# A change to a kernel

A Trainium2 kernel in raw Bass. Each change is traced through the code before it is run; then its result is given, and at the end why.

## The inputs

From the reference program:

~~~python
kernel_name = 'mk_cond_seq_d2_seqx_r4_9a159a'
~~~

The reference program's inputs, by name, type and shape:

~~~text
x: float32 [64, 64, 256]
cond_1024: float32 [64, 256]
mask_BxS_bf0: bool [64, 64]
L0_cond_Wqkv: float32 [256, 768]
L0_cond_Wproj: float32 [256, 256]
L0_cond_bproj: float32 [256]
L0_cond_W1: float32 [256, 1024]
L0_cond_b1: float32 [1024]
L0_cond_W2: float32 [1024, 256]
L0_cond_b2: float32 [256]
L0_cond_g1: float32 [256]
L0_cond_be1: float32 [256]
L0_cond_g2: float32 [256]
L0_cond_be2: float32 [256]
L0_cond_Wada: float32 [256, 1536]
L0_cond_bada: float32 [1536]
L1_cond_w_adaln1: float32 [512, 256]
L1_cond_b_adaln1: float32 [512]
L1_cond_w_adaln2: float32 [512, 256]
L1_cond_b_adaln2: float32 [512]
L1_cond_wq: float32 [256, 256]
L1_cond_bq: float32 [256]
L1_cond_wk: float32 [256, 256]
L1_cond_bk: float32 [256]
L1_cond_wv: float32 [256, 256]
L1_cond_bv: float32 [256]
L1_cond_wo: float32 [256, 256]
L1_cond_bo: float32 [256]
L1_cond_w1: float32 [1024, 256]
L1_cond_b1: float32 [1024]
L1_cond_w2: float32 [256, 1024]
L1_cond_b2: float32 [256]
~~~

## The kernel

This version passes the check below. Parts that the changes do not touch are left out, as marked.

~~~python
from contextlib import ExitStack
import numpy as np
import concourse.bass as bass
from concourse import mybir
F32 = mybir.dt.float32
F32R = mybir.dt.float32r
BF16 = mybir.dt.bfloat16
U8 = mybir.dt.uint8
ALU = mybir.AluOpType
ACT = mybir.ActivationFunctionType
AX = mybir.AxisListType
P = 128
NSEQ, S, D = 64, 64, 256
H, HD = 16, 16
MLP = 1024
BS = 8
NB = NSEQ // BS
BT = BS * S
NT = BT // P
KT = D // P
MC = MLP // P
PAIRS = P // (2 * HD)
PP = H // 4
VW = 4 * HD + 2
# ... lines 25 to 29 left out
COLS = {}
# ... lines 31 to 36 left out
ROWS = ("bproj_0", "bproj_1", "b2_0", "b2_1", "bada_gt_a", "bada_gt_m")
class Step:
    def __init__(self, attn, mlp, nxt, before_attn=None, before_mlp=None, late=False):
        self.attn, self.mlp, self.nxt = attn, mlp, nxt
        self.before_attn, self.before_mlp, self.late = before_attn, before_mlp, late
def even_step(i):
    return Step((2 * i - 1, 0, i), (2 * i - 2, 1, i - 2), (2 * i, 1, i - 1), (1, i - 2), (0, i - 1))
def odd_step(i, last=False):
    nxt = (2 * i + 1, 1, i) if last else (2 * i + 1, 0, i + 1)
# ... lines 46 to 48 left out
    step(Step((1, 0, 1), (0, 0, 0), (2, 1, 0), (0, 0), None, late=True))
# ... lines 50 to 57 left out
def wait(eng, sem, value):
    if isinstance(value, int) and value <= 0:
        return
    eng.wait_ge(sem, value)
def build(nc, a, out):
    with ExitStack() as ctx:
        def sb(name, shape, dt=F32):
            return ctx.enter_context(nc.sbuf_tensor(name, shape, dt))
        def sem(name):
            return ctx.enter_context(nc.semaphore(name))
        def sems(name):
            return [sem(f"{name}_l0"), sem(f"{name}_l1")]
        ident = sb("ident", [P, P])
# ... lines 71 to 73 left out
        rows = sb("rows", [P, len(ROWS), D])
        wqkv = [[sb(f"wqkv{l}_{part}", [P, KT, 3 * D], F32R) for part in ("hi", "lo")] for l in range(2)]
        wproj = [sb(f"wproj{l}", [P, KT, D]) for l in range(2)]
        w1 = [[sb(f"w1_{l}_{part}", [P, KT, MLP], F32R) for part in ("hi", "lo")] for l in range(2)]
        w2 = [sb(f"w2_{l}", [P, MC, D]) for l in range(2)]
        mod_mul = sb("mod_mul", [P, 2, 2, KT, NSEQ])
        mod_add = sb("mod_add", [P, 2, 2, KT, NSEQ])
        carrier = sb("carrier", [P, 1])
        gelu_carrier = sb("gelu_carrier", [P, 1])
        bk_par = sb("bk_par", [P, 2])
# ... lines 84 to 89 stand in the diff
        x_attn = [sb(f"x_attn{l}", [P, NT, D]) for l in range(2)]
        xn = sb("xn", [P, NT, D])
        xm = [sb(f"xm_{part}", [P, KT, BT], F32R) for part in ("hi", "lo")]
        gate_bias = sb("gate_bias", [P, 2, D])
        gate_a = sb("gate_a", [P, NT, D])
# ... lines 95 to 98 left out
        qexp = sb("qexp", [P, KT, BS, PAIRS, S])
        kpar = sb("kpar", [P, KT, 2, BT])
        vals = sb("vals", [P, BS, PP, VW])
# ... lines 102 to 110 left out
        gate_m = sb("gate_m", [P, NT, D])
# ... lines 112 to 115 left out
        hid = sb("hid", [P, MC, BT])
        gated_m = sb("gated_m", [P, 2, D])
        tmp_mod = sb("tmp_mod", [P, 2, BT])
        wada = hid[:, 0:6, :].rearrange("p a b -> p (a b)").rearrange("p (k n) -> p k n", k=KT)
        wad1 = probsT[:, :, :].rearrange("p k n -> p (k n)").rearrange("p (k n) -> p k n", k=KT)
        wad2 = attnT[:, :, :].rearrange("p k n -> p (k n)").rearrange("p (k n) -> p k n", k=KT)
        stage_wqkv = [[x_in[1][:, :, :].rearrange("p t d -> p (t d)")[:, 0:3 * D], x_attn[1][:, :, :].rearrange("p t d -> p (t d)")[:, 0:3 * D]],
                      [hid[:, 4:7, :].rearrange("p a b -> p (a b)")[:, k * 3 * D:(k + 1) * 3 * D] for k in range(KT)]]
        stage_w1 = [[hid[:, 2 * k:2 * k + 2, :].rearrange("p a b -> p (a b)") for k in range(KT)],
# ... lines 125 to 127 left out
        def attn_to(l, b):
            return x_attn[0 if isinstance(b, int) and b == NB - 1 else l]
        def mlp_to(l, b):
            return x_in[1] if l == 0 else attn_to(l, b)
        bank_s = [ctx.enter_context(nc.psum_tensor(f"bank_s{i}", [P, 512], F32)) for i in range(2)]
        bank_t = [ctx.enter_context(nc.psum_tensor(f"bank_t{i}", [P, 512], F32)) for i in range(2)]
        bank_o = [ctx.enter_context(nc.psum_tensor(f"bank_o{i}", [P, 512], F32)) for i in range(2)]
        bank_l = [ctx.enter_context(nc.psum_tensor(f"bank_l{i}", [P, 512], F32)) for i in range(2)]
        q_bank, k_bank = (bank_t[0], bank_s[0]), (bank_t[1], bank_s[1])
        v_at = (bank_o[1][:, 0:D], bank_o[1][:, D:2 * D], bank_t[0][:, 0:D], bank_t[1][:, 0:D])
        gate_dram = nc.dram_tensor("gate_table", [2, NSEQ, D], F32, kind="Internal").ap()
        const_loaded, cond_loaded, cols_loaded = sem("const_loaded"), sem("cond_loaded"), sem("cols_loaded")
        rows_loaded, wada_loaded, wad1_loaded = sem("rows_loaded"), sem("wada_loaded"), sem("wad1_loaded")
        wqkv_loaded, wproj_loaded, w1_loaded, w2_loaded = sems("wqkv_loaded"), sems("wproj_loaded"), sems("w1_loaded"), sems("w2_loaded")
        zeroed, setup_dve, setup_exp = sem("zeroed"), sem("setup_dve"), sem("setup_exp")
        bk_ready, pool_const = sem("bk_ready"), sem("pool_const")
        silu_ready, mods_done, gates_done, fold_done = sem("silu_ready"), sem("mods_done"), sem("gates_done"), sem("fold_done")
        tables_ready, gates_ready = sem("tables_ready"), sem("gates_ready")
        x_loaded, gate_a_loaded, gate_m_loaded = sem("x_loaded"), sem("gate_a_loaded"), sem("gate_m_loaded")
        pad_loaded, pad_ready = sem("pad_loaded"), sem("pad_ready")
        stored = sem("stored")
        stats_done_a, var_done_a, rstd_done_a, xn_done_a = sem("stats_done_a"), sem("var_done_a"), sem("rstd_done_a"), sem("xn_done_a")
        aggr_done_a = sem("aggr_done_a")
        xnT_done_a, mod_mul_a, mod_add_a = sem("xnT_done_a"), sem("mod_mul_a"), sem("mod_add_a")
        hi_done_a, lo_done_a, hi_done_m, lo_done_m = sem("hi_done_a"), sem("lo_done_a"), sem("hi_done_m"), sem("lo_done_m")
        wqkv_hi, wqkv_lo, w1_hi, w1_lo = sems("wqkv_hi"), sems("wqkv_lo"), sems("w1_hi"), sems("w1_lo")
        qk_done, v_done = sem("qk_done"), sem("v_done")
        q_act, q_dve, k_act, k_dve = sem("q_by_act"), sem("q_by_dve"), sem("k_by_act"), sem("k_by_dve")
        v_act, v_dve = sem("v_by_act"), sem("v_by_dve")
        scores_done, max_done, shifted, probs_ready = sem("scores_done"), sem("max_done"), sem("shifted"), sem("probs_ready")
        probsT_done, probsT_ready, pv_done, recip_done = sem("probsT_done"), sem("probsT_ready"), sem("pv_done"), sem("recip_done")
        attn_n_ready, attn_nT_done, attnT_ready = sem("attn_n_ready"), sem("attn_nT_done"), sem("attnT_ready")
        proj_done = sem("proj_done")
        res_a_ready, attn_out = sems("res_a_ready"), sems("attn_out")
        block1_ready = sem("block1_ready")
        proj_gated = sem("proj_gated")
        proj_read = [proj_gated, attn_out[1]]
        bias_a, bias_m = sem("gated_bias_a"), sem("gated_bias_m")
        stats_done_m, aggr_done_m, var_done_m, rstd_done_m, xn_done_m = sem("stats_done_m"), sem("aggr_done_m"), sem("var_done_m"), sem("rstd_done_m"), sem("xn_done_m")
        xnT_done_m, mod_mul_m, mod_add_m = sem("xnT_done_m"), sem("mod_mul_m"), sem("mod_add_m")
        up_done, gelu_done, down_done = sem("up_done"), sem("gelu_done"), sem("down_done")
        res_m_ready, mlp_out = sems("res_m_ready"), sems("mlp_out")
        down_gated = sem("down_gated")
        down_read = [down_gated, mlp_out[1]]
        x_v = a["x"].rearrange("(b t p) d -> b p t d", t=NT, p=P)
        out_v = out.rearrange("(b t p) d -> b p t d", t=NT, p=P)
        gate_v = gate_dram.rearrange("g (b t s) d -> g b s t d", t=NT, s=2)
        def col(name, k=0):
            at = COLS[name][0] + k
            return cols[:, at:at + 1]
        def row(name):
            return rows[:, ROWS.index(name), :]
        block = ctx.enter_context(nc.Block())
        @block.sync
        def _(sp):
            def load_x(b):
                sp.dma_start(attn_in(0, b)[:, :, :], x_v[b]).then_inc(x_loaded, 16)
            def load_gate(which, dst, b, loaded):
                for s in range(2):
                    src = gate_v[which, b, s]
                    sp.dma_start(dst[s * S:(s + 1) * S, :, :], src.unsqueeze(0).to_broadcast([S, NT, D])).then_inc(loaded, 8 * 2)
            def load_pad(at):
                sp.dma_start(pad_u8[:, :], a["pad"][bass.ds(at, BT)].unsqueeze(0).to_broadcast([P, BT])).then_inc(pad_loaded, 16)
# ... lines 191 to 202 stand in the diff
            sp.dma_start(wad1, a["wad1"].rearrange("(k p) n -> p k n", p=P)).then_inc(wad1_loaded, 16)
            sp.dma_start(wad2, a["wad2"].rearrange("(k p) n -> p k n", p=P)).then_inc(wad1_loaded, 16)
# ... lines 205 to 211 stand in the diff
            sp.wait_ge(gates_ready, 2)
            sp.dma_start(gate_dram.rearrange("g s d -> s g d"), gates[:, :, :]).then_inc(stored, 16)
            sp.wait_ge(stored, 16)
            load_gate(0, gate_a, 0, gate_a_loaded)
            load_gate(1, gate_m, 0, gate_m_loaded)
            sp.wait_ge(wqkv_lo[0], KT)
            load_x(1)
            load_pad(0)
            sp.wait_ge(w1_lo[0], KT)
            load_stage(stage_w1[1], "w1_1", w1_loaded[1])
            def step(st):
                if st.attn:
                    _, l, b = st.attn
                    more = not (isinstance(b, int) and b == NB - 1)
# ... lines 226 to 231 stand in the diff
                    wait(sp, attn_out[0], NT * (b + 1))
                    if isinstance(b, int) and b == 0:
                        load_x(2)
                    elif not (isinstance(b, int) and b == 1):
                        load_x(b + 1)
                    load_gate(0, gate_a, b + 1, gate_a_loaded)
                if st.attn and l == 1 and more:
                    wait(sp, pad_ready, b + 1)
                if st.mlp and lm == 0 and not (isinstance(bm, int) and bm == NB - 1):
                    wait(sp, down_gated, NT * (bm + 1))
                    load_gate(1, gate_m, bm + 1, gate_m_loaded)
# ... lines 243 to 249 stand in the diff
            def first_use(sem_, value=16):
                if sem_.name not in seen:
                    seen.add(sem_.name)
                    pe.wait_ge(sem_, value)
            def norm_transposes(n, xn_done, done, banks, free):
                wait(pe, xn_done, NT * (n + 1))
                for k in range(KT):
                    free(k)
# ... lines 258 to 267 stand in the diff
                return mm
            def transposes_a(n, after_step=None):
                def free(k):
                    if after_step is not None:
                        wait(pe, shifted, BS * after_step + 7 + k)
                norm_transposes(n, xn_done_a, xnT_done_a, bank_s, free)
            def transposes_m(m):
                def free(k):
                    if m_before[0] is not None:
                        lp, bp = m_before[0]
                        wait(pe, down_read[lp], NT * bp + 3 + k)
                norm_transposes(m, xn_done_m, xnT_done_m, bank_l, free)
            m_before = [None]
# ... lines 281 to 293 stand in the diff
                    if t == 2:
                        wait(pe, q_act, 6 * n + 3)
                        wait(pe, q_dve, 2 * n + 1)
                    if t == 3:
                        wait(pe, k_act, 2 * n + 2)
                    split_products(v_at[t], lambda k, w, x: xm[x][:, k, t * P:(t + 1) * P], lambda k, w, x: wqkv[l][w][:, k, 2 * D:3 * D]).then_inc(v_done, 1)
            def scores(n, l, b, s):
# ... lines 301 to 309 left out
                bank = bank_s[s % 2]
                mask = causal[:, :] if l == 0 else pad_bf[:, s * S:(s + 1) * S]
                pe.matmul(bank[:, :].rearrange("p (g k) -> p g k", k=S), identb[:, :], mask.unsqueeze(1).to_broadcast([P, H // 2, S]), start=True, stop=False)
                for j in range(KT):
                    for u in range(2):
                        pp = 2 * j + u
                        mm = pe.matmul(bank[:, pp * P:(pp + 1) * P].rearrange("p (e k) -> p e k", e=2), qexp[:, j, s, 2 * u:2 * u + 2, :].rearrange("p a q -> p (a q)"),
                                       kpar[:, j, :, s * S:(s + 1) * S], start=False, stop=(pp == PP - 1))
                mm.then_inc(scores_done, 1)
            def probs_transposes(n, s):
# ... lines 320 to 325 left out
                for pp in range(PP):
                    mm = pe.transpose(bank_t[s % 2][:, pp * P:(pp + 1) * P], probs[:, s % 4, pp * P:(pp + 1) * P], ident[:, :])
                mm.then_inc(probsT_done, 1)
            def pv(n, l, s, before):
                if isinstance(n, int) and n == 0 and s == 0:
                    pe.wait_ge(gates_ready, 2)
# ... lines 332 to 338 left out
                for pp in range(PP):
                    mm = pe.matmul(bank_o[s % 2][:, pp * VW:(pp + 1) * VW], probsT[:, s % 2, pp * P:(pp + 1) * P], vals[:, s, pp, :], start=True, stop=True)
                mm.then_inc(pv_done, 1)
            def attn_transpose(n, s):
                wait(pe, attn_n_ready, 16 * n + 2 * s + 2)
                pe.transpose(bank_o[s % 2][:, OT0:OT0 + P], attn_n[:, s % 2, :, :, :].rearrange("p a e d -> p (a e d)"), ident[:, :]).then_inc(attn_nT_done, 1)
            def project(n, l, t):
                first_use(wproj_loaded[l])
                wait(pe, attnT_ready, BS * n + 2 * t + 2)
                for k in range(KT):
                    mm = pe.matmul(bank_o[0][:, 0:D], attnT[:, k, t * P:(t + 1) * P], wproj[l][:, k, :], start=(k == 0), stop=(k == KT - 1))
                mm.then_inc(proj_done, 1)
            def up(m, l, c):
# ... lines 352 to 407 stand in the diff
                    transposes_m(m)
# ... lines 409 to 423 stand in the diff
                for g in range(1, BS // 2):
                    if g != 2:
                        scores(n, l, b, 2 * g)
                    if st.mlp and g == 1:
                        up(m, lm, 4)
# ... lines 429 to 453 left out
                    project(n, l, g - 1)
                for s in (6, 7):
                    probs_transposes(n, s)
                if st.nxt and not st.late:
                    transposes_a(st.nxt[0], after_step=n)
                if st.mlp:
                    down(m, lm, bm, 3, 0, 4)
# ... lines 461 to 472 stand in the diff
            pe.wait_ge(cols_loaded, 16)
            pe.wait_ge(zeroed, 3)
            schedule(pe, step)
        @block.vector
        def _(dve):
# ... lines 478 to 481 left out
            def variances(n, st_, mv, ve, done, aggr, var, read):
# ... lines 483 to 486 left out
                    dve.bn_aggr(mv[:, t, :], st_[:, t, :]).then_inc(aggr, 1)
                wait(dve, aggr, NT * (n + 1))
                dve.tensor_scalar(ve[:, :], mv[:, :, 1], EPS, None, ALU.add).then_inc(var, 1)
            def normalise(n, x, mv, rstd, rstd_done, done):
# ... lines 491 to 510 stand in the diff
                    dve.tensor_tensor(xm[1][:, k, :], tmp_mod[:, k, :], xm[0][:, k, :].bitcast(F32), ALU.subtract).then_inc(lo, 1)
            def weights_rest(stages, w, hi, lo):
                for k in range(KT):
                    dve.wait_ge(hi, k + 1)
                    dve.tensor_tensor(w[1][:, k, :], stages[k], w[0][:, k, :].bitcast(F32), ALU.subtract).then_inc(lo, 1)
            def tile_stats_a(n, l, b, t):
                arrived = (x_loaded, 16 * (b + 1)) if l == 0 else (mlp_out[0], NT * b + t + 1)
# ... lines 518 to 521 left out
                for t in range(NT):
                    tile_stats_a(n, l, b, t)
                variances_a(n)
# ... lines 525 to 532 stand in the diff
                variances(m, stats_m, mv_m, ve_m, stats_done_m, aggr_done_m, var_done_m, xn_done_m)
            def normalise_mlp(m, l, b, n):
                wait(dve, xnT_done_a, KT * (n + 1))
                normalise(m, attn_to(l, b), mv_m, rstd_m, rstd_done_m, xn_done_m)
            def queries(n, l, j):
                wait(dve, qk_done, 4 * n + 2 * j + 1)
                wait(dve, scores_done, BS * n)
                for pr in (3,):
                    r = slice(32 * pr, 32 * pr + 32)
                    dst, src = qexp[r, j, :, pr, :], q_bank[j][r, :].rearrange("p (s q) -> p s q", q=S)
# ... lines 543 to 547 left out
            def keys(n, l):
                wait(dve, qk_done, 4 * n + 4)
# ... lines 550 to 555 left out
            def values(n, t):
                wait(dve, v_done, NT * n + max(t + 1, 2))
                wait(dve, pv_done, BS * n)
                src = v_at[t][S:2 * S, :].rearrange("p (a b e d) -> p a b e d", a=PP, b=2, e=2)
# ... lines 560 to 574 left out
            def divide(n, s):
                bank = bank_o[s % 2][:, 0:PP * VW].rearrange("p (a w) -> p a w", a=PP)
# ... lines 577 to 580 left out
                for b in range(2):
                    r = slice(b * S, (b + 1) * S)
                    src = bank[r, :, b * 2 * HD:(b + 1) * 2 * HD].rearrange("p a (e d) -> p a e d", e=2)
                    dve.tensor_tensor(attn_n[r, s % 2, :, :, :], src, recip[r, s % 2, :, :].unsqueeze(3).to_broadcast([S, PP, 2, HD]), ALU.mult).then_inc(attn_n_ready, 1)
            def add_projection(n, l, b, t):
                wait(dve, proj_done, NT * n + t + 1)
                if l == 0:
                    wait(dve, gate_a_loaded, 32 * (b + 1))
                    dve.tensor_tensor(gated_a[:, t % 2, :], bank_o[0][:, 0:D], gate_a[:, t, :], ALU.mult).then_inc(proj_gated, 1)
                    wait(dve, proj_gated, NT * b + t + 1)
                    src = gated_a[:, t % 2, :]
                else:
                    src = bank_o[0][:, 0:D]
                wait(dve, res_a_ready[l], NT * b + t + 1)
                if isinstance(n, int) and n == 1:
                    dve.tensor_tensor(src, src, attn_in(l, b)[:, t, :], ALU.add).then_inc(block1_ready, 1)
                    return
                if l == 0:
                    wait(dve, mlp_out[0], NT * b)
                elif isinstance(b, int) and b == NB - 1:
                    dve.wait_ge(mlp_out[0], NT * NB)
                else:
                    wait(dve, stored, 16 * (b + 1))
                dve.tensor_tensor(attn_to(l, b)[:, t, :], src, attn_in(l, b)[:, t, :], ALU.add).then_inc(attn_out[l], 1)
            def take_place(t):
# ... lines 606 to 616 stand in the diff
                        dve.wait_ge(block1_ready, t + 1)
# ... lines 618 to 686 stand in the diff
                if st.mlp:
# ... lines 688 to 693 stand in the diff
                    if st.mlp and t == 2:
                        rest(m, hi_done_m, lo_done_m)
                    values(n, t)
# ... lines 697 to 704 stand in the diff
                    if not both_first:
                        tile_stats_m(n, l, b, t)
                    if st.mlp and t > 0:
                        add_down(m, lm, bm, t)
                        if st.late:
                            tile_stats_a(*st.nxt, t)
# ... lines 711 to 736 left out
                if st.nxt and not st.late:
                    rest(st.nxt[0], hi_done_a, lo_done_a)
                add_tiles(3)
                if st.late:
                    variances_a(st.nxt[0])
# ... lines 742 to 748 stand in the diff
        def _(act):
            def queries(n, l, j):
                wait(act, qk_done, 4 * n + 2 * j + 1)
                wait(act, scores_done, BS * n)
                for pr in (0, 1, 2):
                    r = slice(32 * pr, 32 * pr + 32)
                    bias = 0.0 if l == 0 else cols[r, COLS["bq"][0] + j:COLS["bq"][0] + j + 1]
                    act.activation(qexp[r, j, :, pr, :], q_bank[j][r, :].rearrange("p (s q) -> p s q", q=S), ACT.Identity, bias=bias).then_inc(q_act, 1)
            def keys(n, l):
                wait(act, qk_done, 4 * n + 2)
                for e, name in enumerate(("even", "odd")):
                    bias = 0.0 if l == 0 else bk_par[:, e:e + 1]
                    act.activation(kpar[:, 0, e, :], k_bank[0][:, :], ACT.Identity, bias=bias, scale=col(name)).then_inc(k_act, 1)
            def values(n, t):
                wait(act, v_done, NT * n + max(t + 1, 2))
                wait(act, pv_done, BS * n)
                src = v_at[t][0:S, :].rearrange("p (a b e d) -> p a b e d", a=PP, b=2, e=2)
                for e in range(2):
                    dst = vals[e * S:(e + 1) * S, 2 * t, :, 0:4 * HD].rearrange("p a (b e d) -> p a b e d", b=2, e=2)
                    act.activation(dst[:, :, :, e, :], src[:, :, :, e, :], ACT.Copy).then_inc(v_act, 1)
# ... lines 769 to 798 left out
            def weights_hi(stages, w, loaded, hi):
                act.wait_ge(loaded, 16 * KT)
                for k in range(KT):
                    act.activation(w[0][:, k, :], stages[k], ACT.Copy).then_inc(hi, 1)
# ... lines 803 to 811 left out
            def step(st):
                if st.mlp:
                    m, lm, bm = st.mlp
# ... lines 815 to 826 left out
                if st.mlp:
                    modulated_hi(m, mod_add_m, hi_done_m, (v_done, NT * (n + 1)))
                    load_gelu()
                    for c in range(MC // 2):
                        gelu(m, lm, c)
                exps(n, 0)
                exps(n, 1)
                for g in range(1, BS // 2):
                    read_probsT(n, 2 * g - 2)
# ... lines 836 to 845 stand in the diff
                    read_attnT(n, 2 * g - 2)
# ... lines 847 to 852 stand in the diff
                    modulated_hi(st.nxt[0], mod_add_a, hi_done_a)
                read_attnT(n, 6)
                read_attnT(n, 7)
                if isinstance(n, int) and n == 0:
                    weights_hi(stage_w1[1], w1[1], w1_loaded[1], w1_hi[1])
                if st.late:
# ... lines 859 to 861 left out
        def _(pool):
            def rstd(n, ve, out_, var, xn_done, done):
                wait(pool, var, n + 1)
                wait(pool, xn_done, NT * n)
                pool.tensor_tensor(out_[:, :], ve[:, :], half_neg[:, :], ALU.pow).then_inc(done, 1)
            def residual(l, b, kind, xn_done, count):
# ... lines 868 to 872 left out
                for t in range(NT):
                    if l == 0:
                        pool.tensor_tensor(gate_bias[:, t % 2, :], gate[:, t, :], bias, ALU.mult).then_inc(gated, 1)
# ... lines 876 to 883 stand in the diff
                    pool.wait_ge(hi, k + 1)
                    pool.tensor_tensor(w[1][:, k, :], stages[k], w[0][:, k, :].bitcast(F32), ALU.subtract).then_inc(lo, 1)
            def step(st):
                if st.mlp:
# ... lines 888 to 894 stand in the diff
                first = st.attn and isinstance(st.attn[0], int) and st.attn[0] == 0
                if st.nxt:
                    rstd(st.nxt[0], ve_a, rstd_a, var_done_a, xn_done_a, rstd_done_a)
                if first:
                    weights_rest(stage_w1[0], w1[0], w1_hi[0], w1_lo[0])
                    weights_rest(stage_wqkv[1], wqkv[1], wqkv_hi[1], wqkv_lo[1])
# ... lines 901 to 950 left out
~~~

## The check

Each version is built for the chip and then run in the instruction-level simulator with its race detector on. The run must end, and the outputs must be finite and agree with the reference within bounds. A version can fail by a data race, a semaphore race, a deadlock, NaN or inf, wrong values, a read of memory that it has not written, or a refusal by the build. The simulator fills memory that was never written with NaN and refuses most reads of bytes that still belong to an earlier tile.

## Change 1, to the kernel above

~~~diff
--- before.py
+++ after.py
@@ -84,6 +84,7 @@
         half_neg = sb("half_neg", [P, NT])
         condT = sb("condT", [P, KT, NSEQ])
         siluT = sb("siluT", [P, KT, NSEQ])
+        table_tmp = sb("table_tmp", [P, KT, NSEQ])
         col1 = sb("col1", [P, 8])
         gates = sb("gates", [NSEQ, 2, D])
         x_in = [sb("x_in", [P, NT, D]), sb("x_mid", [P, NT, D])]
@@ -191,12 +192,14 @@
             def load_stage(stages, name, loaded):
                 for k in range(KT):
                     sp.dma_start(stages[k], a[name][k * P:(k + 1) * P, :]).then_inc(loaded, 16)
+            wada_v = a["wada"].rearrange("(k p) n -> p k n", p=P)
             sp.dma_start(condT[:, :, :], a["condT"].rearrange("(k p) n -> p k n", p=P)).then_inc(cond_loaded, 16)
+            load_x(0)
+            sp.dma_start(wada[:, :, 0:2 * D], wada_v[:, :, 0:2 * D]).then_inc(wada_loaded, 16)
             sp.dma_start(cols[:, :], a["cols"]).then_inc(cols_loaded, 16)
             sp.dma_start(ident[:, :], a["ident"]).then_inc(const_loaded, 16)
-            load_x(0)
-            sp.dma_start(wada, a["wada"].rearrange("(k p) n -> p k n", p=P)).then_inc(wada_loaded, 16)
             load_stage(stage_wqkv[0], "wqkv0", wqkv_loaded[0])
+            sp.dma_start(wada[:, :, 2 * D:], wada_v[:, :, 2 * D:]).then_inc(wada_loaded, 16)
             sp.dma_start(identb[:, :], a["identb"]).then_inc(const_loaded, 16)
             sp.dma_start(causal[:, :], a["causal"]).then_inc(const_loaded, 16)
             sp.dma_start(rows[:, :, :], a["rows"].unsqueeze(0).to_broadcast([P, len(ROWS), D])).then_inc(rows_loaded, 16)
@@ -205,7 +208,7 @@
             for l in range(2):
                 sp.dma_start(wproj[l][:, :, :], a[f"wproj{l}"].rearrange("(k p) n -> p k n", p=P)).then_inc(wproj_loaded[l], 16)
                 sp.dma_start(w2[l][:, :, :], a[f"w2_{l}"].rearrange("(k p) n -> p k n", p=P)).then_inc(w2_loaded[l], 16)
-            sp.wait_ge(mods_done, 1)
+            sp.wait_ge(mods_done, 2)
             sp.wait_ge(gates_done, 1)
             load_stage(stage_w1[0], "w1_0", w1_loaded[0])
             load_stage(stage_wqkv[1], "wqkv1", wqkv_loaded[1])
@@ -226,6 +229,11 @@
                 if st.mlp:
                     _, lm, bm = st.mlp
                     if lm == 1:
+                        if not st.attn:
+                            for t in range(NT):
+                                sp.wait_ge(mlp_out[1], NT * bm + t + 1)
+                                sp.dma_start(out_v[bm][:, t, :], attn_to(1, bm)[:, t, :]).then_inc(stored, 16)
+                            return
                         wait(sp, mlp_out[1], NT * (bm + 1))
                         sp.dma_start(out_v[bm], attn_to(1, bm)[:, :, :]).then_inc(stored, 16)
                 if st.attn and l == 0 and more:
@@ -243,7 +251,7 @@
                 if st.attn and l == 1 and more:
                     load_pad((b + 1) * BT)
             schedule(sp, step)
-            sp.wait_ge(stored, 16 * (NB + 1))
+            sp.wait_ge(stored, 16 * (NB + NT))
         @block.tensor
         def _(pe):
             seen = set()
@@ -258,10 +266,12 @@
                     for t in range(NT):
                         mm = pe.transpose(banks[k][:, t * P:(t + 1) * P], xn[:, t, k * P:(k + 1) * P], ident[:, :])
                     mm.then_inc(done, 1)
-            def split_products(out_, lhs, rhs, rest_ready=None):
+            def split_products(out_, lhs, rhs, hi_ready=None, rest_ready=None):
                 terms = ((0, 0), (1, 0), (0, 1))
-                passes = [(k, w, x) for w, x in terms[:2] for k in range(KT)] + [(k, *terms[2]) for k in range(KT)]
+                passes = [(k, w, x) for k in range(KT) for w, x in terms[:2]] + [(k, *terms[2]) for k in range(KT)]
                 for i, (k, w, x) in enumerate(passes):
+                    if hi_ready and x == 0 and w == 0:
+                        wait(pe, hi_ready[0], hi_ready[1] + k + 1)
                     if rest_ready and i == 2 * KT:
                         wait(pe, *rest_ready)
                     mm = pe.matmul(out_, lhs(k, w, x), rhs(k, w, x), start=(i == 0), stop=(i == len(passes) - 1))
@@ -281,13 +291,12 @@
             def qkv(n, l, st_mlp):
                 first_use(wqkv_hi[l], KT)
                 first_use(wqkv_lo[l], KT)
-                wait(pe, hi_done_a, KT * (n + 1))
                 wait(pe, mod_mul_a, KT * (n + 1))
                 for j in range(KT):
                     for c, bank in enumerate((q_bank[j], k_bank[j])):
                         at = c * D + j * P
                         split_products(bank[:, :], lambda k, w, x: wqkv[l][w][:, k, at:at + P], lambda k, w, x: xm[x][:, k, :],
-                                       (lo_done_a, KT * (n + 1)) if j == c == 0 else None).then_inc(qk_done, 1)
+                                       *(((hi_done_a, KT * n), (lo_done_a, KT * (n + 1))) if j == c == 0 else ())).then_inc(qk_done, 1)
                 if st_mlp:
                     transposes_m(st_mlp[0])
                 for t in range(NT):
@@ -352,56 +361,64 @@
                 first_use(w1_hi[l], KT)
                 first_use(w1_lo[l], KT)
                 if c == 0:
-                    wait(pe, hi_done_m, KT * (m + 1))
                     wait(pe, mod_mul_m, KT * (m + 1))
                 if c >= 2:
                     wait(pe, gelu_done, MC * m + c - 1)
                 split_products(bank_l[c % 2][:, :], lambda k, w, x: w1[l][w][:, k, c * P:(c + 1) * P], lambda k, w, x: xm[x][:, k, :],
-                               (lo_done_m, KT * (m + 1)) if c == 0 else None).then_inc(up_done, 1)
-            def down(m, l, b, t, first=0, end=MC):
+                               *(((hi_done_m, KT * m), (lo_done_m, KT * (m + 1))) if c == 0 else ())).then_inc(up_done, 1)
+            def down(m, l, b, t, first=0, end=MC, alone=False):
                 first_use(w2_loaded[l])
+                bank = bank_l[t % 2] if not alone else bank_s[t % 2]
                 if first == 0:
                     if t < 2:
-                        wait(pe, gelu_done, MC * (m + 1))
+                        if not alone:
+                            wait(pe, gelu_done, MC * (m + 1))
                     else:
                         wait(pe, down_read[l], NT * b + t - 1)
                 for c in range(first, end):
-                    mm = pe.matmul(bank_l[t % 2][:, 0:D], hid[:, c, t * P:(t + 1) * P], w2[l][:, c, :], start=(c == 0), stop=(c == MC - 1))
+                    if alone and t == 0:
+                        wait(pe, gelu_done, MC * m + c + 1)
+                    mm = pe.matmul(bank[:, 0:D], hid[:, c, t * P:(t + 1) * P], w2[l][:, c, :], start=(c == 0), stop=(c == MC - 1))
                 if end == MC:
                     mm.then_inc(down_done, 1)
+            def mods(bank, weights, vec):
+                for i, w in enumerate(weights):
+                    for j in range(KT):
+                        for k in range(KT):
+                            o0 = (i * KT + j) * NSEQ
+                            mm = pe.matmul(bank[:, o0:o0 + NSEQ], w[:, k, j * P:(j + 1) * P], vec[:, k, :], start=(k == 0), stop=(k == KT - 1))
+                mm.then_inc(mods_done, 1)
+            def mods_m0_and_gates():
+                pe.wait_ge(wada_loaded, 32)
+                pe.wait_ge(tables_ready, 1)
+                mods(bank_l[0], [wada[:, :, at * D:(at + 1) * D] for at in (4, 3)], siluT)
+                for g, at in enumerate((2, 5)):
+                    for k in range(KT):
+                        mm = pe.matmul(bank_o[0][0:NSEQ, g * D:(g + 1) * D], siluT[:, k, :], wada[:, k, at * D:(at + 1) * D], start=(k == 0), stop=(k == KT - 1))
+                mm.then_inc(gates_done, 1)
+            def mods_l1_and_fold():
+                pe.wait_ge(wad1_loaded, 32)
+                mods(bank_l[1], [w[:, :, h * D:(h + 1) * D] for w in (wad1, wad2) for h in range(2)], condT)
+                first_use(wproj_loaded[1])
+                pe.wait_ge(tables_ready, 2)
+                for k in range(KT):
+                    mm = pe.matmul(bank_l[0][:, 0:D], bv_wide[:, k, :], wproj[1][:, k, :], start=(k == 0), stop=(k == KT - 1))
+                mm.then_inc(fold_done, 1)
             pe.wait_ge(silu_ready, 1)
             pe.wait_ge(wada_loaded, 16)
-            for which, at in enumerate((1, 0, 4, 3)):
-                for j in range(KT):
-                    for k in range(KT):
-                        c0 = at * D + j * P
-                        o0 = (which * KT + j) * NSEQ
-                        mm = pe.matmul(bank_s[0][:, o0:o0 + NSEQ], wada[:, k, c0:c0 + P], siluT[:, k, :], start=(k == 0), stop=(k == KT - 1))
-            mm.then_inc(mods_done, 1)
-            for g, at in enumerate((2, 5)):
-                for k in range(KT):
-                    mm = pe.matmul(bank_o[0][0:NSEQ, g * D:(g + 1) * D], siluT[:, k, :], wada[:, k, at * D:(at + 1) * D], start=(k == 0), stop=(k == KT - 1))
-            mm.then_inc(gates_done, 1)
-            pe.wait_ge(wad1_loaded, 32)
-            for which in range(4):
-                w = (wad1, wad2)[which // 2]
-                for j in range(KT):
-                    for k in range(KT):
-                        c0 = (which % 2) * D + j * P
-                        o0 = (which * KT + j) * NSEQ
-                        mm = pe.matmul(bank_l[0][:, o0:o0 + NSEQ], w[:, k, c0:c0 + P], condT[:, k, :], start=(k == 0), stop=(k == KT - 1))
-            mm.then_inc(mods_done, 1)
+            mods(bank_l[0], [wada[:, :, at * D:(at + 1) * D] for at in (1, 0)], siluT)
             pe.wait_ge(const_loaded, 48)
-            pe.wait_ge(tables_ready, 1)
             transposes_a(0)
             def step(st):
                 m_before[0] = st.before_mlp
                 if st.mlp and isinstance(st.mlp[0], int) and st.mlp[0] == 0:
-                    pe.wait_ge(tables_ready, 3)
+                    pe.wait_ge(tables_ready, 4)
                 if st.attn:
                     n, l, b = st.attn
                     before = (*(st.before_attn or (None, None)), b)
                     qkv(n, l, st.mlp)
+                    if isinstance(n, int) and n == 0:
+                        mods_m0_and_gates()
                 if st.mlp:
                     m, lm, bm = st.mlp
                 if not st.attn:
@@ -409,15 +426,12 @@
                     for c in range(MC):
                         up(m, lm, c)
                     for t in range(NT):
-                        down(m, lm, bm, t)
+                        down(m, lm, bm, t, alone=True)
                     return
                 for s in (0, 1):
                     scores(n, l, b, s)
                 if isinstance(n, int) and n == 0:
-                    first_use(wproj_loaded[1])
-                    for k in range(KT):
-                        mm = pe.matmul(bank_l[1][:, 0:D], bv_wide[:, k, :], wproj[1][:, k, :], start=(k == 0), stop=(k == KT - 1))
-                    mm.then_inc(fold_done, 1)
+                    mods_l1_and_fold()
                 if st.mlp:
                     for c in range(MC // 2):
                         up(m, lm, c)
@@ -461,12 +475,17 @@
                 for s in (6, 7):
                     pv(n, l, s, before)
                 if st.mlp:
-                    down(m, lm, bm, 3, 4, MC if st.late else 6)
+                    down(m, lm, bm, 3, 4, 6)
                 for s in (6, 7):
                     attn_transpose(n, s)
-                if st.mlp and not st.late:
-                    down(m, lm, bm, 3, 6, MC)
-                project(n, l, 3)
+                if st.late:
+                    down(m, lm, bm, 3, 6, 7)
+                    project(n, l, 3)
+                    down(m, lm, bm, 3, 7, MC)
+                else:
+                    if st.mlp:
+                        down(m, lm, bm, 3, 6, MC)
+                    project(n, l, 3)
                 if st.nxt and st.late:
                     transposes_a(st.nxt[0], after_step=n)
             bv_wide = cols[:, COLS["bv"][0]:COLS["bv"][0] + KT].unsqueeze(2).to_broadcast([P, KT, P])
@@ -491,20 +510,27 @@
                 wait(dve, rstd_done, n + 1)
                 for t in range(NT):
                     dve.tensor_scalar(xn[:, t, :], x[:, t, :], mv[:, t, 0:1], rstd[:, t:t + 1], ALU.subtract, ALU.mult).then_inc(done, 1)
-            def modulate(n, l, b, norm, banks, xnT_done, mul, add, last=None):
+            def modulate(n, l, b, norm, banks, xnT_done, mul, add, last=None, soon=False):
                 if last:
                     wait(dve, *last)
-                for k in range(KT):
+                def times(k):
                     wait(dve, xnT_done, KT * n + k + 1)
                     src = banks[k][:, :].rearrange("p (s q) -> p s q", q=S)
                     tmp = tmp_mod[:, k, :].rearrange("p (s q) -> p s q", q=S)
                     factor = mod_mul[:, l, norm, k, bass.ds(BS * b, BS)].unsqueeze(2).to_broadcast([P, BS, S])
                     dve.tensor_tensor(tmp, src, factor, ALU.mult).then_inc(mul, 1)
-                for k in range(KT):
+                def plus(k):
                     wait(dve, mul, KT * n + k + 1)
                     tmp = tmp_mod[:, k, :].rearrange("p (s q) -> p s q", q=S)
                     term = mod_add[:, l, norm, k, bass.ds(BS * b, BS)].unsqueeze(2).to_broadcast([P, BS, S])
                     dve.tensor_tensor(tmp, tmp, term, ALU.add).then_inc(add, 1)
+                for k in range(KT):
+                    times(k)
+                    if soon:
+                        plus(k)
+                if not soon:
+                    for k in range(KT):
+                        plus(k)
             def rest(n, hi, lo):
                 for k in range(KT):
                     wait(dve, hi, KT * n + k + 1)
@@ -525,8 +551,8 @@
             def normalise_a(n, l, b, m=-1):
                 wait(dve, xnT_done_m, KT * (m + 1))
                 normalise(n, attn_in(l, b), mv_a, rstd_a, rstd_done_a, xn_done_a)
-            def modulate_a(n, l, b, m=None):
-                modulate(n, l, b, 0, bank_s, xnT_done_a, mod_mul_a, mod_add_a, None if m is None else (lo_done_m, KT * (m + 1)))
+            def modulate_a(n, l, b, m=None, soon=False):
+                modulate(n, l, b, 0, bank_s, xnT_done_a, mod_mul_a, mod_add_a, None if m is None else (lo_done_m, KT * (m + 1)), soon)
             def tile_stats_m(m, l, b, t):
                 tile_stats(m, attn_to(l, b), t, (attn_out[l], NT * b + t + 1), stats_m, stats_done_m, aggr_done_m)
             def variances_m(m):
@@ -606,11 +632,11 @@
                 dve.wait_ge(block1_ready, t + 1)
                 dve.wait_ge(mlp_out[0], t + 1)
                 dve.tensor_copy(x_attn[0][:, t, :], gated_a[:, t % 2, :]).then_inc(attn_out[0], 1)
-            def add_down(m, l, b, t):
+            def add_down(m, l, b, t, banks=bank_l):
                 wait(dve, down_done, NT * m + t + 1)
                 if l == 0:
                     wait(dve, gate_m_loaded, 32 * (b + 1))
-                    dve.tensor_tensor(gated_m[:, t % 2, :], bank_l[t % 2][:, 0:D], gate_m[:, t, :], ALU.mult).then_inc(down_gated, 1)
+                    dve.tensor_tensor(gated_m[:, t % 2, :], banks[t % 2][:, 0:D], gate_m[:, t, :], ALU.mult).then_inc(down_gated, 1)
                     wait(dve, down_gated, NT * b + t + 1)
                     src = gated_m[:, t % 2, :]
                     if isinstance(b, int) and b == 0:
@@ -618,69 +644,69 @@
                     else:
                         wait(dve, attn_out[1], NT * (b - 1) + t + 1)
                 else:
-                    src = bank_l[t % 2][:, 0:D]
+                    src = banks[t % 2][:, 0:D]
                 wait(dve, res_m_ready[l], NT * b + t + 1)
                 dve.tensor_tensor(mlp_to(l, b)[:, t, :], src, attn_to(l, b)[:, t, :], ALU.add).then_inc(mlp_out[l], 1)
-            dve.memset(qexp[:, :, :, :, :], 0.0).then_inc(zeroed, 1)
-            dve.memset(vals[:, :, :, :], 0.0).then_inc(zeroed, 1)
             dve.wait_ge(setup_exp, 1)
             dve.tensor_scalar(siluT[:, :, :], siluT[:, :, :], 1.0, None, ALU.add).then_inc(setup_dve, 1)
             dve.wait_ge(setup_dve, 1)
             dve.reciprocal(siluT[:, :, :], siluT[:, :, :]).then_inc(setup_dve, 1)
             dve.wait_ge(setup_dve, 2)
             dve.tensor_tensor(siluT[:, :, :], siluT[:, :, :], condT[:, :, :], ALU.mult).then_inc(silu_ready, 1)
-            dve.wait_ge(zeroed, 2)
-            for e in range(2):
-                i = dve.memset(vals[e * S:(e + 1) * S, :, :, 4 * HD + e:4 * HD + e + 1], 1.0)
-            i.then_inc(zeroed, 1)
             stats_a(0, 0, 0)
             normalise_a(0, 0, 0)
             dve.wait_ge(cols_loaded, 16)
             for i, name in enumerate(("bada_sc_a", "bada_sc_m", "sc1_1", "sc2_1")):
                 at = COLS[name][0]
                 dve.tensor_scalar(col1[:, 2 * i:2 * i + 2], cols[:, at:at + 2], 1.0, None, ALU.add).then_inc(setup_dve, 1)
+            def table_l0(norm, g, be, sh):
+                earlier = 6 + 4 * norm
+                for k in range(KT):
+                    sc_ps = bank_l[0][:, k * NSEQ:(k + 1) * NSEQ]
+                    one = col1[:, 2 * norm + k:2 * norm + k + 1]
+                    dve.tensor_scalar(mod_mul[:, 0, norm, k, :], sc_ps, one, col(g, k), ALU.add, ALU.mult).then_inc(setup_dve, 1)
+                    dve.tensor_scalar(table_tmp[:, k, :], sc_ps, one, col(be, k), ALU.add, ALU.mult).then_inc(setup_dve, 1)
+                for k in range(KT):
+                    sh_ps = bank_l[0][:, (KT + k) * NSEQ:(KT + k + 1) * NSEQ]
+                    dve.wait_ge(setup_dve, earlier + 2 * k + 2)
+                    i = dve.scalar_tensor_tensor(out=mod_add[:, 0, norm, k, :], in0=sh_ps, scalar=col(sh, k), in1=table_tmp[:, k, :], op0=ALU.add, op1=ALU.add)
+                i.then_inc(tables_ready, 1)
+            def table_m0_and_gates():
+                dve.wait_ge(mods_done, 2)
+                dve.wait_ge(tables_ready, 1)
+                table_l0(1, "g2", "be2", "bada_sh_m")
+                dve.wait_ge(gates_done, 1)
+                dve.wait_ge(rows_loaded, 16)
+                for g, name in enumerate(("bada_gt_a", "bada_gt_m")):
+                    dve.tensor_tensor(gates[:, g, :], bank_o[0][0:NSEQ, g * D:(g + 1) * D], rows[0:NSEQ, ROWS.index(name), :], ALU.add).then_inc(gates_ready, 1)
+            def tables_l1_and_fold():
+                dve.wait_ge(mods_done, 3)
+                for norm, sh in enumerate(("sh1_1", "sh2_1")):
+                    for k in range(KT):
+                        sc_ps = bank_l[1][:, (2 * norm * KT + k) * NSEQ:(2 * norm * KT + k + 1) * NSEQ]
+                        sh_ps = bank_l[1][:, ((2 * norm + 1) * KT + k) * NSEQ:((2 * norm + 1) * KT + k + 1) * NSEQ]
+                        dve.tensor_scalar(mod_mul[:, 1, norm, k, :], sc_ps, col1[:, 4 + 2 * norm + k:5 + 2 * norm + k], None, ALU.add)
+                        i = dve.tensor_scalar(mod_add[:, 1, norm, k, :], sh_ps, col(sh, k), None, ALU.add)
+                i.then_inc(tables_ready, 1)
+                dve.wait_ge(fold_done, 1)
+                dve.tensor_tensor(row("bproj_1"), bank_l[0][:, 0:D], row("bproj_1"), ALU.add).then_inc(tables_ready, 1)
+            weights_rest(stage_wqkv[0], wqkv[0], wqkv_hi[0], wqkv_lo[0])
             dve.wait_ge(setup_dve, 6)
             dve.wait_ge(mods_done, 1)
-            n_tab = 6
-            for norm, (g, be, sh) in enumerate((("g1", "be1", "bada_sh_a"), ("g2", "be2", "bada_sh_m"))):
-                for k in range(KT):
-                    sc_ps = bank_s[0][:, (2 * norm * KT + k) * NSEQ:(2 * norm * KT + k + 1) * NSEQ]
-                    sh_ps = bank_s[0][:, ((2 * norm + 1) * KT + k) * NSEQ:((2 * norm + 1) * KT + k + 1) * NSEQ]
-                    one = col1[:, 2 * norm + k:2 * norm + k + 1]
-                    dve.tensor_scalar(mod_mul[:, 0, norm, k, :], sc_ps, one, col(g, k), ALU.add, ALU.mult).then_inc(setup_dve, 1)
-                    dve.tensor_scalar(tmp_mod[:, k, norm * NSEQ:(norm + 1) * NSEQ], sc_ps, one, col(be, k), ALU.add, ALU.mult).then_inc(setup_dve, 1)
-                    n_tab += 2
-                    dve.wait_ge(setup_dve, n_tab)
-                    i = dve.scalar_tensor_tensor(out=mod_add[:, 0, norm, k, :], in0=sh_ps, scalar=col(sh, k), in1=tmp_mod[:, k, norm * NSEQ:(norm + 1) * NSEQ],
-                                                 op0=ALU.add, op1=ALU.add)
-            i.then_inc(tables_ready, 1)
+            table_l0(0, "g1", "be1", "bada_sh_a")
             dve.wait_ge(tables_ready, 1)
-            modulate_a(0, 0, 0)
-            weights_rest(stage_wqkv[0], wqkv[0], wqkv_hi[0], wqkv_lo[0])
+            modulate_a(0, 0, 0, soon=True)
             rest(0, hi_done_a, lo_done_a)
-            dve.wait_ge(gates_done, 1)
-            dve.wait_ge(rows_loaded, 16)
-            for g, name in enumerate(("bada_gt_a", "bada_gt_m")):
-                dve.tensor_tensor(gates[:, g, :], bank_o[0][0:NSEQ, g * D:(g + 1) * D], rows[0:NSEQ, ROWS.index(name), :], ALU.add).then_inc(gates_ready, 1)
-            dve.wait_ge(mods_done, 2)
-            for norm, sh in enumerate(("sh1_1", "sh2_1")):
-                for k in range(KT):
-                    sc_ps = bank_l[0][:, (2 * norm * KT + k) * NSEQ:(2 * norm * KT + k + 1) * NSEQ]
-                    sh_ps = bank_l[0][:, ((2 * norm + 1) * KT + k) * NSEQ:((2 * norm + 1) * KT + k + 1) * NSEQ]
-                    dve.tensor_scalar(mod_mul[:, 1, norm, k, :], sc_ps, col1[:, 4 + 2 * norm + k:5 + 2 * norm + k], None, ALU.add)
-                    i = dve.tensor_scalar(mod_add[:, 1, norm, k, :], sh_ps, col(sh, k), None, ALU.add)
-            i.then_inc(tables_ready, 1)
-            dve.wait_ge(tables_ready, 2)
             def step(st):
                 m = None
                 if st.mlp:
                     m, lm, bm = st.mlp
                 if not st.attn:
                     normalise_mlp(m, lm, bm, m)
-                    modulate(m, lm, bm, 1, bank_l, xnT_done_m, mod_mul_m, mod_add_m)
+                    modulate(m, lm, bm, 1, bank_l, xnT_done_m, mod_mul_m, mod_add_m, soon=True)
                     rest(m, hi_done_m, lo_done_m)
                     for t in range(NT):
-                        add_down(m, lm, bm, t)
+                        add_down(m, lm, bm, t, bank_s)
                     return
                 n, l, b = st.attn
                 queries(n, l, 0)
@@ -688,6 +714,10 @@
                     normalise_mlp(m, lm, bm, n)
                 queries(n, l, 1)
                 keys(n, l)
+                if isinstance(n, int) and n == 0:
+                    table_m0_and_gates()
+                if isinstance(n, int) and n == 1:
+                    dve.wait_ge(tables_ready, 4)
                 if st.mlp:
                     modulate(m, lm, bm, 1, bank_l, xnT_done_m, mod_mul_m, mod_add_m, (lo_done_a, KT * (n + 1)))
                 for t in range(NT):
@@ -697,8 +727,7 @@
                 shift(n, 0)
                 shift(n, 1)
                 if isinstance(n, int) and n == 0:
-                    dve.wait_ge(fold_done, 1)
-                    dve.tensor_tensor(row("bproj_1"), bank_l[1][:, 0:D], row("bproj_1"), ALU.add).then_inc(tables_ready, 1)
+                    tables_l1_and_fold()
                 def add_tiles(t):
                     both_first = st.mlp and lm == l == 0
                     add_projection(n, l, b, t)
@@ -742,7 +771,7 @@
                 variances_m(n)
                 if st.late:
                     normalise_a(*st.nxt, m)
-                    modulate_a(*st.nxt, m)
+                    modulate_a(*st.nxt, m, soon=True)
                     rest(st.nxt[0], hi_done_a, lo_done_a)
             schedule(dve, step)
         @block.scalar
@@ -836,10 +865,6 @@
                     read_probsT(n, 2 * g - 1)
                     exps(n, 2 * g)
                     exps(n, 2 * g + 1)
-                    if isinstance(n, int) and n == 0 and g == 1:
-                        weights_hi(stage_w1[0], w1[0], w1_loaded[0], w1_hi[0])
-                    if isinstance(n, int) and n == 0 and g == 2:
-                        weights_hi(stage_wqkv[1], wqkv[1], wqkv_loaded[1], wqkv_hi[1])
                     if st.mlp and g == 1:
                         for c in (4, 5, 6):
                             gelu(m, lm, c)
@@ -847,6 +872,10 @@
                     read_attnT(n, 2 * g - 1)
                     if st.mlp and g == 1:
                         gelu(m, lm, 7)
+                    if isinstance(n, int) and n == 0 and g == 1:
+                        weights_hi(stage_w1[0], w1[0], w1_loaded[0], w1_hi[0])
+                    if isinstance(n, int) and n == 0 and g == 2:
+                        weights_hi(stage_wqkv[1], wqkv[1], wqkv_loaded[1], wqkv_hi[1])
                 read_probsT(n, 6)
                 read_probsT(n, 7)
                 if st.nxt and not st.late:
@@ -876,8 +905,14 @@
                         wait(pool, gated, NT * b + t + 1)
                     pool.tensor_tensor(x[:, t, :], x[:, t, :], gate_bias[:, t % 2, :] if l == 0 else bias, ALU.add).then_inc(ready[l], 1)
             pool.memset(half_neg[:, :], -0.5).then_inc(pool_const, 1)
+            pool.memset(vals[:, :, :, :], 0.0).then_inc(zeroed, 1)
             pool.wait_ge(pool_const, 1)
             rstd(0, ve_a, rstd_a, var_done_a, xn_done_a, rstd_done_a)
+            pool.memset(qexp[:, :, :, :, :], 0.0).then_inc(zeroed, 1)
+            pool.wait_ge(zeroed, 2)
+            for e in range(2):
+                i = pool.memset(vals[e * S:(e + 1) * S, :, :, 4 * HD + e:4 * HD + e + 1], 1.0)
+            i.then_inc(zeroed, 1)
             pool.wait_ge(rows_loaded, 16)
             def weights_rest(stages, w, hi, lo):
                 for k in range(KT):
@@ -888,7 +923,7 @@
                     m, lm, bm = st.mlp
                 if st.attn:
                     if isinstance(st.attn[0], int) and st.attn[0] == 2:
-                        pool.wait_ge(tables_ready, 3)
+                        pool.wait_ge(tables_ready, 4)
                     residual(st.attn[1], st.attn[2], "a", xn_done_a, NT * (st.attn[0] + 1))
                 if st.mlp:
                     residual(lm, bm, "m", xn_done_m, NT * (m + 1))
~~~

### Trace

**Step 1. Hunks in order.**
- New SBUF buffer `table_tmp` [P, KT, NSEQ] f32, 2·64·4 = 512 bytes per partition.
- SP: `load_x(0)` moves up. The `wada` load splits into columns 0:2D and 2D:, both incrementing `wada_loaded` by 16.
- SP: `mods_done` wait goes from 1 to 2. The last output is stored per tile, and the final `stored` target becomes 16·(NB+NT).
- PE: `split_products` gets `hi_ready` and a new pass order. `down` gets `alone` (bank_s). The `mods` helpers use bank_l[0] and bank_l[1], and `tables_ready` now counts to 4.
- PE: the late `down` of tile 3 is cut around `project`.
- DVE: memsets removed, `soon` added to `modulate`, tables split, `weights_rest` moved earlier, `add_down` takes banks.
- ACT: two `weights_hi` calls move within step 0.
- Pool: takes the memsets of `vals` and `qexp`, and waits `tables_ready` 4.

**Step 2. The split load.** SP issues `wada[:, :, 0:2 * D]` with `.then_inc(wada_loaded, 16)`, then `cols`, `ident` and the KT = 2 stages of wqkv0, then `wada[:, :, 2 * D:]` with `.then_inc(wada_loaded, 16)`. No `sp.wait_ge` is printed among these issues. PE runs `pe.wait_ge(silu_ready, 1)`, then `pe.wait_ge(wada_loaded, 16)`, then `mods` with `at` in (1, 0), which reads columns 0:512. Later `mods_m0_and_gates` waits for 32.

Can the value 16 be met other than by the first load? The Trainium skill's DMA page says a DMA's 16 increments come from up to 16 engines finishing independently, that completion is not FIFO per issuing engine, and that two DMAs in flight sharing one semaphore let a wait for the first pass on the second's early increments. Twelve from the first load plus four from the second give 16. Nothing makes SP hold the second load until PE has passed the wait. So the wait at 16 has no unique set of increments. It can also pass with part of columns 0:512 not landed.

**Step 3. Does another edge order these two loads?** `silu_ready` follows `condT` and the exponential only. The second issue depends on SP program order alone, and all those issues run through without waiting. Neither load is awaited by SP in between. The other shared load semaphores behave differently: `wad1_loaded` is waited at 32 after two loads, `const_loaded` at 48 after three, and `weights_hi` waits `16 * KT` before its first tile. `x_loaded` gets its second load only after `wqkv_lo[0]` reaches KT, and DVE produces those after `stats_a(0, 0, 0)` has consumed load 0. The wada wait is the one partial wait with both loads in flight, so the suspicion stands.

**Step 4. `stored`.** Gate table 16, then stores for b = 0..6 add 7·16, then NT = 4 tiles add 64. The total is 16·12 = 16·(8+4), which equals the final target. The last four are only awaited together. `add_projection` waits 16(b+1) when gate plus b earlier stores total exactly that, and the next store needs later results. This is consistent.

**Step 5. bank_l[0] in setup.** `mods` writes i = 0 scale at columns 0:128 and i = 1 shift at 128:256. `table_l0` reads k·64 and (2+k)·64, which matches. The second mods waits `tables_ready` 1, whose increment is on the last reader. The fold into the same bank waits `tables_ready` 2, set by the norm-1 table. bank_l[1] holds the layer-1 tables, and step 1 on PE waits 4 before its MLP work.

**Step 6. Counts.** `setup_dve` is 2 after silu and 6 after col1. Norm 0 has `earlier` 6 and waits 8 and 10; norm 1 has 10 and waits 12 and 14. `tables_ready` runs 1, 2, 3, 4. `table_tmp` is rewritten only after `tables_ready` 1. DVE waits 4 at n = 1 before its first MLP modulation. `mods_done` reaches 1, 2 and 3 in PE order.

**Step 7. Lifetime of wada, wad1 and wad2.** `hid` is restaged by SP only after `mods_done` 2 and `gates_done` 1, together past every wada read. The transposes that release ACT to write those come after `mods_l1_and_fold` in PE order, and PE matmuls complete in order. Both are safe.

**Step 8. Pool memsets.** ACT and DVE write `qexp` and `vals` only after `qk_done` or `v_done`, and PE does `pe.wait_ge(zeroed, 3)` before `schedule`. The two ones-memsets carry one increment, on the second; an instruction completes only when all eight cores signal, and each core takes its instructions in turn, so the first is done as well. Both targets are SBUF.

**Step 9. `split_products`.** The passes are (0,0,0), (1 as w, k 0), then k = 1 likewise, then x = 1 from i = 4 = 2·KT. hi waits are KT·n+1 and KT·n+2, lo before i = 4. `soon` gives mul and add counts one at a time, both per k.

**Step 10. `down` alone.** Tiles 0 and 1 use bank_s[0] and [1], last read by the final `shift`, which DVE ran before the `mod_mul_m` increments that `up` awaits. Tile 2 waits `down_read[1]` at NT·7+1. Chunk c of tile 0 waits `gelu_done` MC·m+c+1. DVE reads the same `bank_s`.

**Step 11. DVE's earlier `weights_rest`.** It waits `wqkv_hi[0]` before `modulate_a`. Whether ACT makes those before its first `modulated_hi` lies in lines left out, so no deadlock is charged.

**Step 12. Weighing.** The counts, banks and lifetimes close. `pe.wait_ge(wada_loaded, 16)` does not: two unordered loads feed it and either can meet it, at the start of the kernel and on every schedule in which the second issue is not held. The same fault could let PE read unlanded weights, but the ambiguous wait comes first. The forecast is a semaphore race, with some doubt left in case the detector takes one queue's DMAs as ordered.

Verdict before the run: it fails with a semaphore race (chance of passing: 17 in 100).

### Result

The version failed with a semaphore race.

~~~text
SemaphoreRace: PE (I-176) waits for semaphore $104 wada_loaded >= 16, which can be met by SP (I-54) (incremented it to 16) and also by SP (I-59) (incremented it to 32): on hardware the wait may pass after either.
~~~

## Trying a fix

Steps 2 and 12 found this fault: PE I-176 waits `wada_loaded` ($104) `>= 16`, while SP I-54 and I-59 both feed that semaphore. A repair can give the rest of `wada` its own semaphore, keeping the early start on the first columns.

~~~diff
--- before.py
+++ after.py
@@ -140,4 +140,5 @@
         const_loaded, cond_loaded, cols_loaded = sem("const_loaded"), sem("cond_loaded"), sem("cols_loaded")
         rows_loaded, wada_loaded, wad1_loaded = sem("rows_loaded"), sem("wada_loaded"), sem("wad1_loaded")
+        wada_rest_loaded = sem("wada_rest_loaded")
         wqkv_loaded, wproj_loaded, w1_loaded, w2_loaded = sems("wqkv_loaded"), sems("wproj_loaded"), sems("w1_loaded"), sems("w2_loaded")
         zeroed, setup_dve, setup_exp = sem("zeroed"), sem("setup_dve"), sem("setup_exp")
@@ -200,5 +201,5 @@
             sp.dma_start(ident[:, :], a["ident"]).then_inc(const_loaded, 16)
             load_stage(stage_wqkv[0], "wqkv0", wqkv_loaded[0])
-            sp.dma_start(wada[:, :, 2 * D:], wada_v[:, :, 2 * D:]).then_inc(wada_loaded, 16)
+            sp.dma_start(wada[:, :, 2 * D:], wada_v[:, :, 2 * D:]).then_inc(wada_rest_loaded, 16)
             sp.dma_start(identb[:, :], a["identb"]).then_inc(const_loaded, 16)
             sp.dma_start(causal[:, :], a["causal"]).then_inc(const_loaded, 16)
@@ -390,5 +391,5 @@
                 mm.then_inc(mods_done, 1)
             def mods_m0_and_gates():
-                pe.wait_ge(wada_loaded, 32)
+                pe.wait_ge(wada_rest_loaded, 16)
                 pe.wait_ge(tables_ready, 1)
                 mods(bank_l[0], [wada[:, :, at * D:(at + 1) * D] for at in (4, 3)], siluT)
~~~

Each semaphore now has one producing load, so each wait at 16 needs that whole load. PE has passed the first wait before `mods_m0_and_gates`, so both parts are covered there. One semaphore is added, and the limit should hold. The remaining risk is a fault hidden behind the first: a left-out use of `wada_loaded`, or the ACT order around the earlier `weights_rest`. The printed counts and bank lifetimes close, which favours a pass. Chance of passing: 85 in 100.

The patched version passed the check.

The run confirms that one semaphore per part of `wada` is enough for the check; the patched version was not run on a chip. The patch cures the fault: each wait at 16 now has a single load behind it. SP still issues both loads without waiting, so it gives up no overlap and no part of the change, only one more semaphore. The printed code shows no other place to mend.

## Why change 1 failed

The deciding rule comes from the message, and the Trainium skill's DMA page supports it: a DMA's 16 increments come from engines that finish independently, completion is not FIFO per issuing engine, and with two DMAs in flight on one semaphore a wait for the first can pass on increments of the second. Before the change a single load fed `wada_loaded`, so a wait for 16 took all of it.

A chip could be harmed: PE might multiply by columns not yet landed (not run).

The trace in hindsight. Steps 2 and 3 decided it: a partial wait, and no edge holding the second issue. The result settles step 12's doubt: the detector does not take one queue's DMAs as ordered here.

Step 2's twelve plus four gives 16, a valid example. Step 4's 16 + 7·16 + 64 = 192 = 16·12 holds, and so do step 6's 6, 8, 10, 12, 14.

Step 11 rested on left-out ACT lines and said so; the patched version's pass shows no deadlock there. Step 7 relied on left-out lines for the `probsT` waits without saying so.

To carry over. When a change splits one DMA load into two on the same semaphore and waits for the first part alone, check that something holds back the second issue until that wait has passed or the first load has completed. Otherwise give each part its own semaphore, or wait for the sum of both.
